# A change to a kernel

A Trainium2 kernel in Tile. Each change is traced through the code before it is run; then its result is given, and at the end why.

## The inputs

From the reference program:

~~~python
kernel_name = 'mk_gnn_preln_d4_gnn_r16_f88f90'
~~~

The reference program's inputs, by name, type and shape:

~~~text
x: float32 [6250, 128]
src: int32 [206250]
dst: int32 [206250]
edge_weight: float32 [206250]
L0_gnn_W1: float32 [128, 128]
L0_gnn_b1: float32 [128]
L0_gnn_W2: float32 [128, 128]
L0_gnn_b2: float32 [128]
L1_gnn_Wl: float32 [128, 128]
L1_gnn_bl: float32 [128]
L1_gnn_Wr: float32 [128, 128]
L1_gnn_gn_weight: float32 [128]
L1_gnn_gn_bias: float32 [128]
L1_gnn_mean_scale: float32 [128]
L2_gnn_x_clique: float32 [3125, 128]
L2_gnn_W: float32 [128, 128]
L2_gnn_b: float32 [128]
L3_gnn_W_in: float32 [128, 128]
L3_gnn_b_in: float32 [128]
L3_gnn_W_msg: float32 [128, 128]
L3_gnn_W_ih: float32 [384, 128]
L3_gnn_b_ih: float32 [384]
L3_gnn_W_hh: float32 [384, 128]
L3_gnn_b_hh: float32 [384]
L3_gnn_W_out: float32 [128, 128]
L3_gnn_b_out: float32 [128]
~~~

## The kernel

This version passes the check below. Parts that the changes do not touch are left out, as marked.

~~~python
from contextlib import ExitStack
import concourse.bass as bass
import concourse.tile as tile
from concourse import mybir
from concourse._compat import with_exitstack
from concourse.masks import make_identity
F32 = mybir.dt.float32
I32 = mybir.dt.int32
BF16 = mybir.dt.bfloat16
AF = mybir.ActivationFunctionType
ALU = mybir.AluOpType
DVE = mybir.EngineType.DVE
P = 128
D = 128
N = 6250
NB = -(-N // P)
NR = N - (NB - 1) * P
NPAD = NB * P
# ... lines 19 to 22 left out
NQ = 3125
# ... lines 24 to 27 left out
GB = 4
# ... lines 29 to 31 left out
def general(ctx: ExitStack, tc: tile.TileContext, a: dict, out: bass.AP):
    nc = tc.nc
    const = ctx.enter_context(tc.tile_pool(name="const", bufs=1))
    state = ctx.enter_context(tc.tile_pool(name="state", bufs=1))
    small = ctx.enter_context(tc.tile_pool(name="small", bufs=3))
    dram = ctx.enter_context(tc.tile_pool(name="dram", bufs=1, space=bass.MemoryType.DRAM))
    psum = ctx.enter_context(tc.tile_pool(name="psum", bufs=2, space=bass.MemoryType.PSUM))
# ... lines 39 to 46 left out
    before = const.tile([P, P], F32, name="before")
    nc.vector.tensor_scalar(before, iota_f, iota_p, None, op0=ALU.is_gt)
# ... lines 49 to 58 left out
    with tc.tile_pool(name="sort", bufs=1) as sort, tc.tile_pool(name="scan", bufs=2) as scan:
# ... lines 60 to 67 left out
        src, clique = pay1[:, :, 0].bitcast(I32), pay2[:, :, 0].bitcast(I32)
        dst = load_edges(sort, a["dst"], I32, -1, "dst")
        nc.vector.tensor_copy(src, load_edges(scan, a["src"], I32, -1, "run"))
# ... lines 71 to 77 left out
        def place(key, pay, row, blocks):
# ... lines 79 to 132 left out
            slot_i, tile_i = slot.bitcast(I32), hi.bitcast(I32)
# ... lines 134 to 136 left out
            nc.vector.scalar_tensor_tensor(row, bits, float(NT), tile_i,
                                           op0=ALU.mult, op1=ALU.add)
        def scatter(table, blank_dma, row, pay, edges, key):
            sync = mybir.DependencyInfo(mybir.DependencyClass.Sync, mybir.DependencyReason.DATA)
            dmas = []
            for c in range(NC):
                n = P if c < EC else EL
                s = nc.gpsimd.indirect_dma_start(
                    out=table, out_offset=bass.IndirectOffsetOnAxis(ap=row[:n, c : c + 1], axis=0),
                    in_=pay[:n, c, :], in_offset=None)
                tc.declare_no_dep(s.ins, group=key, reason="each edge has a row of its own")
                tc.add_to_no_dep_group(key, s.ins)
                tc.add_manual_dep(s.ins, blank_dma.ins.name, sync, reason="over the blank table")
                dmas.append(s)
            back = nc.sync.dma_start(edges, table.rearrange("(p t) k -> p t k", p=P))
            for s in dmas:
                tc.add_manual_dep(back.ins, s.ins.name, sync, reason="every row")
        row1 = sort.tile([P, NC], I32, name="row1")
        row2 = sort.tile([P, NC], I32, name="row2")
        place(dst, pay1, row1, blocks1)
        scatter(table1, blank1, row1, pay1, edges1, "rows1")
        place(src, pay2, row2, blocks2)
        scatter(table2, blank2, row2, pay2, edges2, "rows2")
    def weights(name, k=D, n=D):
        t = const.tile([k, n], F32, name=name)
        nc.scalar.dma_start(t, a[name])
        return t
    w1, w2, wl, wr, wc = (weights(n) for n in ("W1T", "W2T", "WlT", "WrT", "WcT"))
    w_in, w_msg, w_out = (weights(n) for n in ("W_inT", "W_msg", "W_outT"))
    w_ih, w_hh = weights("W_ihT", D, 3 * D), weights("W_hhT", D, 3 * D)
    b12, bl, b_out = weights("b12", 2), weights("bl", 1), weights("b_out", 1)
    b_in, b_ih, b_hh = weights("b_in", D, 1), weights("b_ih", D, 3), weights("b_hh", D, 3)
    b_rz = const.tile([P, 2], F32, name="b_rz")
    nc.vector.tensor_add(b_rz, b_ih[:, :2], b_hh[:, :2])
    def row_everywhere(name):
        t = const.tile([P, D], F32, name=name)
        nc.scalar.dma_start(t, a[name].to_broadcast([P, D]))
        return t
    mean_scale, gn_weight = row_everywhere("mean_scale"), row_everywhere("gn_weight")
    gn_bias, bc = row_everywhere("gn_bias"), row_everywhere("bc")
    b_res = const.tile([P, D], F32, name="b_res")
    nc.vector.tensor_add(b_res, gn_bias, bc)
    work = ctx.enter_context(tc.tile_pool(name="work", bufs=2))
    ring = ctx.enter_context(tc.tile_pool(name="ring", bufs=6))
    late = ctx.enter_context(tc.tile_pool(name="late", bufs=1))
    agg = late.tile([P, NPAD], F32, name="agg")
    agg2 = late.tile([P, NPAD], F32, name="agg2")
    other = late.tile([P, NPAD], F32, name="other")
    deg1 = late.tile([P, NB], F32, name="deg1")
    deg2 = late.tile([P, NB], F32, name="deg2")
    def rows(table, g, nb):
        return table[g * P : (g + nb) * P, :].rearrange("(b p) f -> p b f", p=P)
    def bcast(t, nb):
        return t[:, None, :].to_broadcast([P, nb, D])
    def flat(t):
        return t.rearrange("p b f -> p (b f)")
    def norm(g, nb, table):
        stats = small.tile([P, GB, 6], F32, name="stats")
        mv = small.tile([P, GB, 2], F32, name="mv")
# ... lines 196 to 198 left out
        std = small.tile([P, GB], F32, name="std")
        nc.vector.tensor_scalar(std[:, :nb], mv[:, :nb, 1], EPS, None, op0=ALU.add)
        nc.scalar.activation(std[:, :nb], std[:, :nb], AF.Sqrt)
        rstd = small.tile([P, GB], F32, name="rstd")
        nc.vector.reciprocal(rstd[:, :nb], std[:, :nb])
        shift = small.tile([P, GB], F32, name="shift")
# ... lines 205 to 209 left out
        if table is not None:
            nc.sync.dma_start(rows(table, g, nb), h[:, g : g + nb, :])
    def gather(tag, table, edges, blocks, acc, weighted, deg):
        nc.vector.memset(acc, 0.0)
        if deg is not None:
            nc.vector.memset(deg, 0.0)
        at = []
        for s in range(NST):
            if s % 4 == 0:
                _, at = nc.values_load_multi_w_load_instructions(
                    blocks[0:1, s : s + 4], engines=[DVE], min_val=0, max_val=NB - 1,
                    skip_runtime_bounds_check_because="counts of the blocks' starts, 1 to NB, less 1")
            rows_g = ring.tile([P, 2, D], F32, name="rows_g")
            hot = ring.tile([P, 2, P], F32, name="hot")
            for k in range(2):
                t = 2 * s + k
                nc.gpsimd.indirect_dma_start(
                    out=rows_g[:, k, :], out_offset=None, in_=table,
                    in_offset=bass.IndirectOffsetOnAxis(ap=edges[:, t, 0:1].bitcast(I32), axis=0))
# ... lines 229 to 237 left out
            if deg is not None:
# ... lines 239 to 241 left out
            into = acc[:, bass.ds(b * P, P)]
            nc.vector.tensor_add(into, into, p[:, :P])
            if deg is not None:
                into = deg[:, bass.ds(b, 1)]
                nc.vector.tensor_add(into, into, p[:, P:])
    def transposed(g, nb):
        p = psum.tile([P, GB * P], F32, name="pT")
# ... lines 249 to 255 left out
    for g, nb in GROUPS:
        if g + nb < NB:
            nc.sync.dma_start(x[:, g : g + nb, :], rows(a["x"], g, nb))
        else:
            if nb > 1:
                nc.sync.dma_start(x[:, g : g + nb - 1, :], rows(a["x"], g, nb - 1))
            nc.sync.dma_start(x[:NR, NB - 1, :], a["x"][(NB - 1) * P :, :])
    node0 = dram.tile([NPAD, D], F32, name="node0")
    node1 = dram.tile([NPAD, D], F32, name="node1")
    node3 = dram.tile([NPAD, D], F32, name="node3")
    for g, nb in GROUPS:
        norm(g, nb, node0)
    gather("0", node0, edges1, blocks1, agg, True, None)
    for g, nb in GROUPS:
# ... lines 270 to 272 left out
        inter = work.tile([P, GB * P], F32, name="wa")
        nc.vector.tensor_mul(inter[:, :w], agg[:, cols], pt[:, :w])
        po = psum.tile([P, GB * P], F32, name="pA")
        for j in range(nb):
            o = po[:, j * D : (j + 1) * D]
            nc.tensor.matmul(o, agg[:, (g + j) * P : (g + j + 1) * P], w1, start=True, stop=False)
            nc.tensor.matmul(o, inter[:, j * P : (j + 1) * P], w2, start=False, stop=False)
            nc.tensor.matmul(o, ones[:2, :], b12, start=False, stop=True)
        full = work.tile([P, GB * P], F32, name="wb")
        nc.scalar.copy(full[:, :w], po[:, :w])
        leaky = work.tile([P, GB * P], F32, name="wc")
        nc.vector.scalar_tensor_tensor(leaky[:, :w], po[:, :w], 0.2, full[:, :w],
                                       op0=ALU.mult, op1=ALU.max)
        xg = flat(x[:, g : g + nb, :])
        nc.vector.tensor_add(xg, xg, leaky[:, :w])
        norm(g, nb, node1)
    gather("2", a["x_clique"], edges2, blocks2, agg2, False, deg2)
    inverse(deg2)
# ... lines 291 to 294 left out
    for g, nb in GROUPS:
        w = nb * P
        pt = transposed(g, nb)
        ht = work.tile([P, GB * P], F32, name="wa")
        nc.scalar.copy(ht[:, :w], pt[:, :w])
        pa = psum.tile([P, GB * D], F32, name="pA")
        pb = psum.tile([P, GB * D], F32, name="pB")
        mean = work.tile([P, GB * D], F32, name="wb")
        for j in range(nb):
            s = slice(j * D, (j + 1) * D)
            nc.tensor.matmul(pa[:, s], agg[:, (g + j) * P : (g + j + 1) * P], wl,
                             start=True, stop=True)
            nc.tensor.matmul(pb[:, s], ht[:, j * P : (j + 1) * P], wr, start=True, stop=False)
            nc.tensor.matmul(pb[:, s], ones[:1, :], bl, start=False, stop=True)
            nc.scalar.activation(mean[:, s], pa[:, s], AF.Copy, scale=deg1[:, g + j : g + j + 1])
        fg = flat(f[:, g : g + nb, :])
        nc.vector.tensor_add(fg, mean[:, :w], pb[:, :w])
        nc.scalar.activation(fg, fg, AF.Gelu)
        for j in range(nb):
            n = P if g + j < NB - 1 else NR
            nc.tensor.matmul(p_sum, ones[:n, :], f[:n, g + j, :], start=g + j == 0,
                             stop=g + j == NB - 1)
    center = const.tile([P, D], F32, name="center")
    nc.vector.scalar_tensor_tensor(center, p_sum, 1.0 / N, mean_scale, op0=ALU.mult, op1=ALU.mult)
    p_sq = psum.tile([P, D], F32, name="pS")
    for g, nb in GROUPS:
        w = nb * P
        nc.vector.tensor_sub(f[:, g : g + nb, :], f[:, g : g + nb, :], bcast(center, nb))
        sq = work.tile([P, GB, D], F32, name="wb")
        nc.scalar.activation(sq[:, :nb, :], f[:, g : g + nb, :], AF.Square)
        for j in range(nb):
            n = P if g + j < NB - 1 else NR
            nc.tensor.matmul(p_sq, ones[:n, :], sq[:n, j, :], start=g + j == 0,
                             stop=g + j == NB - 1)
    gain = const.tile([P, D], F32, name="gain")
    nc.vector.tensor_scalar(gain, p_sq, 1.0 / N, EPS, op0=ALU.mult, op1=ALU.add)
    nc.scalar.activation(gain, gain, AF.Sqrt)
    nc.vector.reciprocal(gain, gain)
    nc.vector.tensor_mul(gain, gain, gn_weight)
    hh = other
    for g, nb in GROUPS:
        cols = slice(g * P, (g + nb) * P)
        w = nb * P
        pa = psum.tile([P, GB * D], F32, name="pA")
        mean = work.tile([P, GB, D], F32, name="wb")
        for j in range(nb):
            s = slice(j * D, (j + 1) * D)
            nc.tensor.matmul(pa[:, s], agg2[:, (g + j) * P : (g + j + 1) * P], wc,
                             start=True, stop=True)
            nc.scalar.activation(mean[:, j, :], pa[:, s], AF.Copy, scale=deg2[:, g + j : g + j + 1])
        xg, hg, fg = (t[:, g : g + nb, :] for t in (x, h, f))
        nc.vector.tensor_mul(fg, fg, bcast(gain, nb))
        nc.gpsimd.tensor_tensor(hg, hg, bcast(b_res, nb), op=ALU.add)
        nc.vector.tensor_add(xg, xg, hg)
        nc.vector.tensor_add(fg, fg, mean[:, :nb, :])
        nc.vector.tensor_add(xg, xg, fg)
        norm(g, nb, None)
        pt = transposed(g, nb)
        ht = work.tile([P, GB * P], F32, name="wa")
        nc.vector.tensor_copy(ht[:, :w], pt[:, :w])
        ph = psum.tile([P, GB * P], F32, name="pB")
        nc.tensor.matmul(ph[:, :w], w_in, ht[:, :w], start=True, stop=True)
        nc.scalar.activation(hh[:, cols], ph[:, :w], AF.Identity, bias=b_in)
        pm = psum.tile([P, GB * D], F32, name="pA")
        for j in range(nb):
            nc.tensor.matmul(pm[:, j * D : (j + 1) * D], hh[:, (g + j) * P : (g + j + 1) * P],
                             w_msg, start=True, stop=True)
        msg = work.tile([P, GB, D], F32, name="wc")
        nc.vector.tensor_copy(flat(msg[:, :nb, :]), pm[:, :w])
        nc.sync.dma_start(rows(node3, g, nb), msg[:, :nb, :])
    gather("3", node3, edges1, blocks1, agg, False, None)
    for g, nb in GROUPS:
# ... lines 367 to 369 left out
        for i in range(2):
            pg = psum.tile([P, GB * P], F32, name="pA")
            c = slice(i * D, (i + 1) * D)
            nc.tensor.matmul(pg[:, :w], w_ih[:, c], agg[:, cols], start=True, stop=False)
            nc.tensor.matmul(pg[:, :w], w_hh[:, c], hh[:, cols], start=False, stop=True)
            gate = work.tile([P, GB * P], F32, name=("wa", "wb")[i])
            nc.scalar.activation(gate[:, :w], pg[:, :w], AF.Sigmoid, bias=b_rz[:, i : i + 1])
            gates.append(gate)
        r, z = gates
        p_in = psum.tile([P, GB * P], F32, name="pB")
        nc.tensor.matmul(p_in[:, :w], w_ih[:, 2 * D :], agg[:, cols], start=True, stop=True)
        p_hn = psum.tile([P, GB * P], F32, name="pB")
        nc.tensor.matmul(p_hn[:, :w], w_hh[:, 2 * D :], hh[:, cols], start=True, stop=True)
        nc.vector.scalar_tensor_tensor(r[:, :w], p_hn[:, :w], b_hh[:, 2:3], r[:, :w],
                                       op0=ALU.add, op1=ALU.mult)
        nc.vector.tensor_add(r[:, :w], r[:, :w], p_in[:, :w])
        new = work.tile([P, GB * P], F32, name="wc")
        nc.scalar.activation(new[:, :w], r[:, :w], AF.Tanh, bias=b_ih[:, 2:3])
        rest = hh[:, cols]
        nc.vector.tensor_sub(rest, rest, new[:, :w])
        nc.vector.tensor_mul(rest, rest, z[:, :w])
        nc.vector.tensor_add(new[:, :w], new[:, :w], rest)
        po = psum.tile([P, GB * D], F32, name="pT")
        for j in range(nb):
            o = po[:, j * D : (j + 1) * D]
            nc.tensor.matmul(o, new[:, j * P : (j + 1) * P], w_out, start=True, stop=False)
            nc.tensor.matmul(o, ones[:1, :], b_out, start=False, stop=True)
        xg = flat(x[:, g : g + nb, :])
        nc.vector.tensor_add(xg, xg, po[:, :w])
        if g + nb < NB:
            nc.sync.dma_start(rows(out, g, nb), x[:, g : g + nb, :])
        else:
            if nb > 1:
                nc.sync.dma_start(rows(out, g, nb - 1), x[:, g : g + nb - 1, :])
            nc.sync.dma_start(out[(NB - 1) * P :, :], x[:NR, NB - 1, :])
WN = 2
KW = WN * NB
SB = 2
SW = SB * P
STRIPS = [(k, min(SB, NB - k * SB)) for k in range(-(-NB // SB))]
NS = len(STRIPS)
TW = 16
TI = 4
NQB = -(-NQ // P)
PW = 4
CB = 4
CHUNKS = [(c, min(CB, NB - c * CB)) for c in range(-(-NB // CB))]
NCH = len(CHUNKS)
# ... lines 418 to 429 stand in the diff
    nc.vector.tensor_copy(identh, ident)
    ones = const.tile([P, P], F32, name="f_ones")
    nc.vector.memset(ones, 1.0)
    node0 = const.tile([P, NS], F32, name="f_node0")
    nc.gpsimd.iota(node0, pattern=[[SW, NS]], base=0, channel_multiplier=WN,
                   allow_small_or_imprecise_dtypes=True)
    def weights(name, k=D, n=D):
        t = const.tile([k, n], F32, name="f_" + name)
        nc.scalar.dma_start(t, a[name])
        return t
    w1, w2, wl, wr, wc = (weights(n) for n in ("W1T", "W2T", "WlT", "WrT", "WcT"))
    w_in, w_msg, w_out = (weights(n) for n in ("W_inT", "W_msg", "W_outT"))
    w_ih, w_hh = weights("W_ihT", D, 3 * D), weights("W_hhT", D, 3 * D)
    b12, bl, b_out = weights("b12", 2), weights("bl", 1), weights("b_out", 1)
    b_in, b_ih, b_hh = weights("b_in", D, 1), weights("b_ih", D, 3), weights("b_hh", D, 3)
    b_rz = const.tile([P, 2], F32, name="f_b_rz")
    nc.vector.tensor_add(b_rz, b_ih[:, :2], b_hh[:, :2])
    def row_everywhere(name):
        t = const.tile([P, D], F32, name="f_" + name)
        nc.scalar.dma_start(t, a[name].to_broadcast([P, D]))
        return t
    mean_scale, gn_weight = row_everywhere("mean_scale"), row_everywhere("gn_weight")
    gn_bias, bc = row_everywhere("gn_bias"), row_everywhere("bc")
    b_res = const.tile([P, D], F32, name="f_b_res")
    nc.vector.tensor_add(b_res, gn_bias, bc)
    cnt_d = dram.tile([NCH, P, CB, NB * P], BF16, name="cnt_d")
# ... lines 456 to 462 stand in the diff
        return table[g * P : (g + nb) * P, :].rearrange("(b p) f -> p b f", p=P)
    def flat(t):
        return t.rearrange("p b f -> p (b f)")
    def load_x(t, g, nb):
        if g + nb < NB:
            nc.sync.dma_start(t[:, :nb, :], rows(a["x"], g, nb))
        else:
            nc.vector.memset(t[96:, nb - 1, :], 0.0)
            if nb > 1:
                nc.sync.dma_start(t[:, : nb - 1, :], rows(a["x"], g, nb - 1))
            nc.sync.dma_start(t[:NR, nb - 1, :], a["x"][(NB - 1) * P :, :])
    def norm(xs, hs, nb):
        stats = small.tile([P, CB, 6], F32, name="f_stats")
        mv = small.tile([P, CB, 2], F32, name="f_mv")
# ... lines 477 to 479 left out
        std = small.tile([P, CB], F32, name="f_std")
        nc.vector.tensor_scalar(std[:, :nb], mv[:, :nb, 1], EPS, None, op0=ALU.add)
        nc.scalar.activation(std[:, :nb], std[:, :nb], AF.Sqrt)
        rstd = small.tile([P, CB], F32, name="f_rstd")
        nc.vector.reciprocal(rstd[:, :nb], std[:, :nb])
        shift = small.tile([P, CB], F32, name="f_shift")
        nc.vector.scalar_tensor_tensor(shift[:, :nb], mv[:, :nb, 0], -1.0, rstd[:, :nb],
                                       op0=ALU.mult, op1=ALU.mult)
        for j in range(nb):
            nc.scalar.activation(hs[:, j, :], xs[:, j, :], AF.Relu,
                                 bias=shift[:, j : j + 1], scale=rstd[:, j : j + 1])
    def split(eng, parts, src, rest):
        eng.tensor_copy(parts[0], src)
# ... lines 493 to 498 stand in the diff
        keep = pool("keep", 1)
        psum = bx.enter_context(tc.tile_pool(name="b_psum", bufs=1, space=bass.MemoryType.PSUM))
        smp = keep.tile([P, NSMP], mybir.dt.int16, name="smp")
        with tc.tile_pool(name="b_first", bufs=1) as first:
            smp_i = first.tile([P, NSMP], I32, name="smp_i")
            with nc.allow_non_contiguous_dma(reason="every 128th edge, once"):
                nc.sync.dma_start(smp_d, a["dst"].rearrange("(s o) -> s o", o=1)[::P, :])
            nc.sync.dma_start(smp_i, smp_d.rearrange("s o -> o s").to_broadcast([P, NSMP]))
# ... lines 507 to 513 left out
        with tc.tile_pool(name="b_x", bufs=3) as xpool:
            for g, nb in GROUPS:
                xs = xpool.tile([P, GB, D], F32, name="xs")
                load_x(xs, g, nb)
                norm(xs, h0[:, g : g + nb, :], nb)
        pay, hot, work = pool("pay", 2), pool("hot", 2), pool("work", 2)
        cnts, turned, once = pool("cnts", 3), pool("turned", 2), pool("once", 1)
        col = {n: a[n].rearrange("(e o) -> e o", o=1) for n in ("src", "dst", "edge_weight")}
        def fetch(t, name, idx):
            nc.gpsimd.indirect_dma_start(out=t, out_offset=None, in_=col[name],
                                         in_offset=bass.IndirectOffsetOnAxis(ap=idx, axis=0))
        def prepare(k):
            n0 = node0[:, k : k + 1]
            junk = once.tile([P, NSMP], BF16, name="junk")
            r = small.tile([P, 1], F32, name="r")
            nc.vector.tensor_scalar(junk, smp, n0, None, op0=ALU.is_lt, op1=ALU.add, accum_out=r)
            at = small.tile([P, 1], F32, name="at")
            nc.vector.tensor_scalar(at, r, 1.0, 0.0, op0=ALU.subtract, op1=ALU.max)
            nc.vector.tensor_scalar(at, at, float(P), float(E - P), op0=ALU.mult, op1=ALU.min)
            at_i = small.tile([P, 1], I32, name="at_i")
            nc.vector.tensor_copy(at_i, at)
            line = pay.tile([P, P], I32, name="line")
            fetch(line, "dst", at_i)
            less = pay.tile([P, P], F32, name="less")
            nc.vector.tensor_scalar(less, line, n0, None, op0=ALU.is_lt)
            c = small.tile([P, 1], F32, name="c")
            nc.vector.tensor_reduce(c, less, axis=mybir.AxisListType.X, op=ALU.add)
            off_i = small.tile([P, 1], I32, name="off_i")
            nc.vector.tensor_scalar(off_i, at, c, float(E - P), op0=ALU.add, op1=ALU.min)
            dst = pay.tile([P, P], I32, name="dst")
            src = pay.tile([P, P], I32, name="src")
            wgt = pay.tile([P, P], F32, name="wgt")
            fetch(dst, "dst", off_i)
            fetch(src, "src", off_i)
            fetch(wgt, "edge_weight", off_i)
            vals = pay.tile([P, 5, P], BF16, name="vals")
            dl = pay.tile([P, P], F32, name="dl")
            nc.vector.tensor_scalar(dl, dst, n0, None, op0=ALU.subtract)
            same = pay.tile([P, P], BF16, name="same")
            for i in range(WN):
                nc.vector.tensor_scalar(same, dl, float(i), None, op0=ALU.is_equal, op1=ALU.add,
                                        accum_out=deg[:, k, i : i + 1])
            sb = pay.tile([P, P], I32, name="sb")
            nc.vector.tensor_scalar(sb, src, 7, None, op0=ALU.arith_shift_right)
            nc.vector.scalar_tensor_tensor(vals[:, 1, :], dl, float(NB), sb,
                                           op0=ALU.mult, op1=ALU.add)
            sl = pay.tile([P, P], I32, name="sl")
            nc.vector.tensor_scalar(sl, src, P - 1, None, op0=ALU.bitwise_and)
            nc.vector.tensor_copy(vals[:, 0, :], sl)
            rest = pay.tile([P, P], F32, name="rest")
            split(nc.gpsimd, [vals[:, i, :] for i in (2, 3, 4)], wgt, rest)
            pv = psum.tile([P, 5, P], BF16, name="pX", bufs=2)
            for i in range(5):
                nc.tensor.transpose(pv[:, i, :], vals[:, i, :], identh)
            by_edge = pay.tile([P, 5, P], BF16, name="by_edge")
            nc.scalar.copy(by_edge, pv)
            return by_edge
        def count(k, nb, by_edge):
            mats = [cnts.tile([P, NB, P], BF16, name="cnt") for _ in range(nb)]
            for t0 in range(0, nb * P // WN, TW):
                tq = TW // TI
                def at(i, n):
                    v = by_edge[:, i, t0 : t0 + TW].rearrange("p (q o t) -> p q o t", o=1, t=TI)
                    return v.to_broadcast([P, tq, n, TI])
                def count_up(n):
                    return iota[:, None, :n, :].to_broadcast([P, tq, n, TI])
# ... lines 580 to 586 left out
                for q in range(0, TW, PW):
                    pc = psum.tile([P, PW * KW], F32, name="pC", bufs=2)
                    pw = psum.tile([P, PW * KW], F32, name="pW", bufs=2)
# ... lines 590 to 595 left out
                                             start=j == 0, stop=j == 2)
                    n0 = (t0 + q) * WN
                    nn = PW * WN
                    def by_block(p):
                        return p.rearrange("p (n b) -> p b n", b=NB)
                    nc.scalar.copy(mats[n0 // P][:, :, n0 % P : n0 % P + nn], by_block(pc))
                    nc.scalar.copy(edge_w[:, :, n0 : n0 + nn], by_block(pw))
# ... lines 603 to 608 stand in the diff
                    n = min(8, NB - q)
                    pt = psum.tile([P, 8, P], BF16, name="pX", bufs=2)
                    for i in range(n):
                        nc.tensor.transpose(pt[:, i, :], mats[j][:, q + i, :], identh)
                    tt = turned.tile([P, 8, P], BF16, name="tt")
                    nc.vector.tensor_copy(tt[:, :n, :], pt[:, :n, :])
                    for c in range(q // CB, -(-(q + n) // CB)):
                        m = min(CB, NB - c * CB)
                        i = c * CB - q
                        nc.sync.dma_start(cntT_d[c, :, g, : m * P], flat(tt[:, i : i + m, :]))
        def layer0(k, nb):
            g, w = k * SB, nb * P
# ... lines 621 to 624 left out
            agg = work.tile([P, SW], F32, name="agg")
            nc.scalar.copy(agg[:, :w], pl[:, :w])
# ... lines 627 to 629 left out
            inter = work.tile([P, SW], F32, name="inter")
            nc.vector.tensor_mul(inter[:, :w], agg[:, :w], pt[:, :w])
            po = psum.tile([P, SW], F32, name="pD")
            for j in range(nb):
                s = slice(j * P, (j + 1) * P)
                nc.tensor.matmul(po[:, s], agg[:, s], w1, start=True, stop=False)
                nc.tensor.matmul(po[:, s], inter[:, s], w2, start=False, stop=False)
                nc.tensor.matmul(po[:, s], ones[:2, :], b12, start=False, stop=True)
            full = work.tile([P, SW], F32, name="full")
            nc.scalar.copy(full[:, :w], po[:, :w])
            nc.vector.scalar_tensor_tensor(full[:, :w], po[:, :w], 0.2, full[:, :w],
                                           op0=ALU.mult, op1=ALU.max)
            xs = work.tile([P, SB, D], F32, name="xs0")
            load_x(xs, g, nb)
            nc.vector.tensor_add(flat(xs[:, :nb, :]), flat(xs[:, :nb, :]), full[:, :w])
            h1 = work.tile([P, SB, D], F32, name="h1")
# ... lines 646 to 655 stand in the diff
                nc.tensor.transpose(pt[:, j * P : (j + 1) * P], h1[:, j, :], ident)
            ht = work.tile([P, SW], F32, name="ht0")
            nc.scalar.copy(ht[:, :w], pt[:, :w])
            pf = psum.tile([P, SW], F32, name="pD")
            for j in range(nb):
                s = slice(j * P, (j + 1) * P)
                nc.tensor.matmul(pf[:, s], ht[:, s], wr, start=True, stop=False)
                nc.tensor.matmul(pf[:, s], ones[:1, :], bl, start=False, stop=True)
            fs = work.tile([P, SB, D], F32, name="fs")
            nc.scalar.copy(flat(fs[:, :nb, :]), pf[:, :w])
            nc.sync.dma_start(rows(f_d, g, nb), fs[:, :nb, :])
        ready = [prepare(0)]
        for k, nb in STRIPS:
            if k + 1 < NS:
                ready.append(prepare(k + 1))
            count(k, nb, ready.pop(0))
            layer0(k, nb)
        nc.sync.dma_start(deg_d.rearrange("s p w -> p s w"), deg)
        found = small.tile([P, 1], F32, name="found")
        nc.vector.tensor_reduce(found, deg, axis=mybir.AxisListType.XY, op=ALU.add)
        p_all = psum.tile([1, 1], F32, name="pL")
# ... lines 677 to 726 stand in the diff
        n = min(NQ - g * P, nb * P)
        if n < nb * P:
            nc.sync.dma_start(xq[:, nb - 1, :], a["x_clique"][NQ - 1 :, :].to_broadcast([P, D]))
        if n >= P:
# ... lines 731 to 739 stand in the diff
    last_rows = late.tile([P, P], F32, name="last_rows")
    nc.vector.tensor_copy(last_rows, last_row.to_broadcast([P, P]))
    p_last = psum.tile([P, D], F32, name="pS")
# ... lines 743 to 753 stand in the diff
        pa = psum.tile([P, CB * D], F32, name="pA")
        for j in range(nb):
            s = slice(j * D, (j + 1) * D)
            nc.tensor.matmul(pa[:, s], agg[:, s], wl, start=True, stop=True)
        for j in range(nb):
            nc.vector.scalar_tensor_tensor(f[:, g + j, :], pa[:, j * D : (j + 1) * D],
                                           inv1[:, g + j : g + j + 1], f[:, g + j, :],
                                           op0=ALU.mult, op1=ALU.add)
        fg = flat(f[:, g : g + nb, :])
        nc.scalar.activation(fg, fg, AF.Gelu)
        for j in range(nb):
            n = P if g + j < NB - 1 else NR
            nc.tensor.matmul(p_sum, ones[:n, :], f[:n, g + j, :], start=g + j == 0,
                             stop=g + j == NB - 1)
    center = late.tile([P, D], F32, name="center")
    nc.vector.scalar_tensor_tensor(center, p_sum, 1.0 / N, mean_scale, op0=ALU.mult, op1=ALU.mult)
    inv2 = late.tile([P, NB], F32, name="inv2")
    by_source = deg2.rearrange("p d s -> p s d")
    nc.vector.tensor_reduce(inv2, by_source, axis=mybir.AxisListType.X, op=ALU.add)
    nc.vector.tensor_scalar(inv2, inv2, 1.0, None, op0=ALU.max)
    nc.vector.reciprocal(inv2, inv2)
    to_last = late.tile([P, NB], F32, name="to_last")
    nc.vector.tensor_reduce(to_last, by_source[:, :, NQB:], axis=mybir.AxisListType.X, op=ALU.add)
    nc.vector.tensor_mul(to_last, to_last, inv2)
    def bcast(t, nb):
        return t[:, None, :].to_broadcast([P, nb, D])
    p_sq = psum.tile([P, D], F32, name="pS")
    for g, nb in GROUPS:
        nc.vector.tensor_sub(f[:, g : g + nb, :], f[:, g : g + nb, :], bcast(center, nb))
        sq = work.tile([P, GB, D], F32, name="wb")
        nc.scalar.activation(sq[:, :nb, :], f[:, g : g + nb, :], AF.Square)
        for j in range(nb):
            n = P if g + j < NB - 1 else NR
            nc.tensor.matmul(p_sq, ones[:n, :], sq[:n, j, :], start=g + j == 0,
                             stop=g + j == NB - 1)
    gain = late.tile([P, D], F32, name="gain")
    nc.vector.tensor_scalar(gain, p_sq, 1.0 / N, EPS, op0=ALU.mult, op1=ALU.add)
# ... lines 791 to 797 stand in the diff
        cols = slice(g * P, g * P + w)
        agg = work.tile([P, CB * P], F32, name="wa")
        nc.scalar.copy(agg[:, :w], acc[:, :w])
        pa = psum.tile([P, CB * D], F32, name="pA")
# ... lines 802 to 818 stand in the diff
        for j in range(nb):
            nc.tensor.transpose(pt[:, j * P : (j + 1) * P], h[:, j, :], ident)
        ht = work.tile([P, CB * P], F32, name="wc")
        nc.scalar.copy(ht[:, :w], pt[:, :w])
        ph = psum.tile([P, CB * P], F32, name="pB")
        nc.tensor.matmul(ph[:, :w], w_in, ht[:, :w], start=True, stop=True)
        nc.scalar.activation(hh[:, cols], ph[:, :w], AF.Identity, bias=b_in)
        pm = psum.tile([P, CB * D], F32, name="pT")
        for j in range(nb):
            nc.tensor.matmul(pm[:, j * D : (j + 1) * D], hh[:, (g + j) * P : (g + j + 1) * P],
# ... lines 829 to 837 stand in the diff
        agg = work.tile([P, CB * P], F32, name="wa")
        nc.scalar.copy(agg[:, :w], acc[:, :w])
        gates = []
        for i in range(2):
            pg = psum.tile([P, CB * P], F32, name="pA")
            s = slice(i * D, (i + 1) * D)
            nc.tensor.matmul(pg[:, :w], w_ih[:, s], agg[:, :w], start=True, stop=False)
            nc.tensor.matmul(pg[:, :w], w_hh[:, s], hh[:, cols], start=False, stop=True)
            gate = work.tile([P, CB * P], F32, name=("wb", "wc")[i])
            nc.scalar.activation(gate[:, :w], pg[:, :w], AF.Sigmoid, bias=b_rz[:, i : i + 1])
            gates.append(gate)
        r, z = gates
        p_in = psum.tile([P, CB * P], F32, name="pB")
        nc.tensor.matmul(p_in[:, :w], w_ih[:, 2 * D :], agg[:, :w], start=True, stop=True)
        p_hn = psum.tile([P, CB * P], F32, name="pT")
        nc.tensor.matmul(p_hn[:, :w], w_hh[:, 2 * D :], hh[:, cols], start=True, stop=True)
        nc.vector.scalar_tensor_tensor(r[:, :w], p_hn[:, :w], b_hh[:, 2:3], r[:, :w],
                                       op0=ALU.add, op1=ALU.mult)
        nc.vector.tensor_add(r[:, :w], r[:, :w], p_in[:, :w])
        new = work.tile([P, CB * P], F32, name="wd")
        nc.scalar.activation(new[:, :w], r[:, :w], AF.Tanh, bias=b_ih[:, 2:3])
        keep_h = hh[:, cols]
        nc.vector.tensor_sub(keep_h, keep_h, new[:, :w])
        nc.vector.tensor_mul(keep_h, keep_h, z[:, :w])
        nc.vector.tensor_add(new[:, :w], new[:, :w], keep_h)
        po = psum.tile([P, CB * D], F32, name="pA")
        for j in range(nb):
# ... lines 865 to 878 stand in the diff
        flag = keep.tile([1, 1], I32, name="flag")
        fast(tc, a, out, flag)
        found = nc.values_load(flag[0:1, 0:1], min_val=0, max_val=2 * E,
                               skip_runtime_bounds_check_because="a count of edges, each at most twice")
        with tc.If(found != E):
            general(tc, a, out)
def kernel(**inputs):
# ... lines 886 to 889 left out
    arrays = {
        "x": v["x"],
        "src": v["src"],
        "dst": v["dst"],
        "edge_weight": v["edge_weight"],
        "W1T": v["L0_gnn_W1"].T,
        "W2T": v["L0_gnn_W2"].T,
        "b12": np.stack([v["L0_gnn_b1"], v["L0_gnn_b2"]]),
        "WlT": v["L1_gnn_Wl"].T,
        "WrT": v["L1_gnn_Wr"].T,
        "bl": v["L1_gnn_bl"][None, :],
        "gn_weight": v["L1_gnn_gn_weight"][None, :],
        "gn_bias": v["L1_gnn_gn_bias"][None, :],
        "mean_scale": v["L1_gnn_mean_scale"][None, :],
        "x_clique": v["L2_gnn_x_clique"],
        "WcT": v["L2_gnn_W"].T,
        "bc": v["L2_gnn_b"][None, :],
        "W_inT": v["L3_gnn_W_in"].T,
        "b_in": v["L3_gnn_b_in"][:, None],
        "W_msg": v["L3_gnn_W_msg"],
        "W_ihT": v["L3_gnn_W_ih"].T,
        "b_ih": v["L3_gnn_b_ih"].reshape(3, D).T,
        "W_hhT": v["L3_gnn_W_hh"].T,
        "b_hh": v["L3_gnn_b_hh"].reshape(3, D).T,
        "W_outT": v["L3_gnn_W_out"].T,
        "b_out": v["L3_gnn_b_out"][None, :],
# ... lines 916 to 927 left out
~~~

## The check

Each version is built for the chip and then run in the instruction-level simulator with its race detector on. The run must end, and the outputs must be finite and agree with the reference within bounds. A version can fail by a data race, a semaphore race, a deadlock, NaN or inf, wrong values, a read of memory that it has not written, or a refusal by the build. The simulator fills memory that was never written with NaN and refuses most reads of bytes that still belong to an earlier tile. Tile gives a tile its slot at its first write; tiles of one tag take their slots in the order in which the code first writes them, while other ready work may be reordered; a deadlock over slots is found when the kernel is built.

## Change 1, to the kernel above

~~~diff
--- before.py
+++ after.py
@@ -418,12 +418,14 @@
 KB = 7
 KQ = 5
 NSMP = -(-E // P)
+F32R = mybir.dt.float32r
 @with_exitstack
 def fast(ctx: ExitStack, tc: tile.TileContext, a: dict, out: bass.AP, flag: bass.AP):
     nc = tc.nc
     const = ctx.enter_context(tc.tile_pool(name="f_const", bufs=1))
     dram = ctx.enter_context(tc.tile_pool(name="f_dram", bufs=1, space=bass.MemoryType.DRAM))
     small = ctx.enter_context(tc.tile_pool(name="f_small", bufs=3))
+    deg2 = const.tile([P, NB, NB], F32, name="f_deg2")
     ident = const.tile([P, P], F32, name="f_ident")
     make_identity(nc, ident)
     identh = const.tile([P, P], BF16, name="f_identh")
@@ -456,7 +458,8 @@
     cntT_d = dram.tile([NCH, P, NQB, CB * P], BF16, name="cntT_d")
     u_d = dram.tile([NPAD, D], F32, name="u_d")
     f_d = dram.tile([NPAD, D], F32, name="f_d")
-    h_d = dram.tile([NPAD, 3 * D], BF16, name="h_d")
+    h_d = dram.tile([NPAD, 2 * D], F32R, name="h_d")
+    x_d = dram.tile([NPAD, D], F32, name="x_d")
     smp_d = dram.tile([NSMP, 1], I32, name="smp_d")
     deg_d = dram.tile([NS, P, WN], F32, name="deg_d")
     def rows(table, g, nb):
@@ -493,6 +496,9 @@
         eng.tensor_tensor(rest, src, parts[0], op=ALU.subtract)
         eng.tensor_copy(parts[1], rest)
         eng.tensor_tensor(parts[2], rest, parts[1], op=ALU.subtract)
+    def halves(eng, parts, src):
+        eng.tensor_copy(parts[0], src)
+        eng.tensor_tensor(parts[1], src, parts[0], op=ALU.subtract)
     with ExitStack() as bx:
         def pool(name, bufs):
             return bx.enter_context(tc.tile_pool(name="b_" + name, bufs=bufs))
@@ -603,6 +609,19 @@
             for j in range(nb):
                 g = k * SB + j
                 nc.sync.dma_start(cnt_d[g // CB, :, g % CB, :], flat(mats[j]))
+                for b0, b1 in ((0, 25), (25, NB)):
+                    s0 = once.tile([P, 25, P // 2], BF16, name="s0")[:, : b1 - b0]
+                    s1 = once.tile([P, 25, P // 4], F32, name="s1")[:, : b1 - b0]
+                    m, n = mats[j][:, b0:b1], P // 2
+                    nc.gpsimd.tensor_tensor(s0, m[:, :, :n], m[:, :, n:], op=ALU.add)
+                    n //= 2
+                    nc.gpsimd.tensor_tensor(s1, s0[:, :, :n], s0[:, :, n:], op=ALU.add)
+                    while n > 2:
+                        n //= 2
+                        nc.gpsimd.tensor_tensor(s1[:, :, :n], s1[:, :, :n], s1[:, :, n : 2 * n],
+                                                op=ALU.add)
+                    nc.gpsimd.tensor_tensor(deg2[:, g, b0:b1], s1[:, :, 0], s1[:, :, 1],
+                                            op=ALU.add)
                 if g >= NQB:
                     continue
                 for q in range(0, NB, 8):
@@ -646,10 +665,8 @@
             norm(xs, h1, nb)
             nc.gpsimd.tensor_tensor(xs[:, :nb, :], xs[:, :nb, :], h1[:, :nb, :], op=ALU.add)
             nc.sync.dma_start(rows(u_d, g, nb), xs[:, :nb, :])
-            parts = work.tile([P, SB, 3, D], BF16, name="parts")
-            rest = work.tile([P, SB, D], F32, name="rest0")
-            split(nc.gpsimd, [parts[:, :nb, i, :] for i in range(3)], h1[:, :nb, :],
-                  rest[:, :nb, :])
+            parts = work.tile([P, SB, 2, D], F32R, name="parts")
+            halves(nc.gpsimd, [parts[:, :nb, i, :] for i in range(2)], h1[:, :nb, :])
             nc.sync.dma_start(rows(h_d, g, nb), parts[:, :nb].rearrange("p b i f -> p b (i f)"))
             pt = psum.tile([P, SW], F32, name="pD")
             for j in range(nb):
@@ -677,50 +694,51 @@
         nc.tensor.matmul(p_all, found, ones[:, :1], start=True, stop=True)
         nc.vector.tensor_copy(flag, p_all)
     late = ctx.enter_context(tc.tile_pool(name="f_late", bufs=1))
-    split_pool = ctx.enter_context(tc.tile_pool(name="f_parts", bufs=2))
-    ring = ctx.enter_context(tc.tile_pool(name="f_ring", bufs=5))
+    ring = ctx.enter_context(tc.tile_pool(name="f_ring", bufs=3))
+    wide = ctx.enter_context(tc.tile_pool(name="f_wide", bufs=2))
     work = ctx.enter_context(tc.tile_pool(name="f_work", bufs=2))
     psum = ctx.enter_context(tc.tile_pool(name="f_psum", bufs=1, space=bass.MemoryType.PSUM))
-    def dense(parts, table, by_node, seen=None):
+    def dense(parts, table, by_node):
+        last, step, dve = (NB, KB, 4) if by_node else (NQB, KQ, 3)
         for c, nb in CHUNKS:
             w = nb * P
             acc = psum.tile([P, CB * P], F32, name="acc", bufs=2)
-            last = NB if by_node else NQB
-            step = KB if by_node else KQ
             for q in range(0, last, step):
                 if by_node:
                     t = ring.tile([P, CB, KB, P], BF16, name="ring")
                     nc.sync.dma_start(
                         t[:, :nb].rearrange("p b k n -> p b (k n)"),
                         table[c, :, :nb, q * P : (q + KB) * P])
+                    t = t[:, :nb].rearrange("p b k n -> p k b n")
                 else:
-                    t = ring.tile([P, KQ, CB * P], BF16, name="ring")
-                    nc.sync.dma_start(t[:, :, :w], table[c, :, q : q + KQ, :w])
+                    t = ring.tile([P, KQ, CB, P], BF16, name="ring")
+                    nc.sync.dma_start(t[:, :, :nb].rearrange("p k b n -> p k (b n)"),
+                                      table[c, :, q : q + KQ, :w])
+                    t = t[:, :, :nb]
+                some = wide.tile([P, 4, CB, P], F32R, name="some")
+                others = wide.tile([P, 3, CB, P], F32R, name="others")
+                nc.vector.tensor_copy(some[:, :dve, :nb], t[:, :dve])
+                nc.scalar.copy(others[:, : step - dve, :nb], t[:, dve:])
                 for i in range(step):
-                    rhs = t[:, :nb, i, :] if by_node else t[:, i, :w]
-                    for j in range(3):
+                    rhs = some[:, i, :nb] if i < dve else others[:, i - dve, :nb]
+                    for j in range(2):
                         nc.tensor.matmul(acc[:, :w], parts[:, q + i, j, :], rhs,
-                                         start=q + i + j == 0, stop=q + i + j == last + 1)
-                if seen is not None:
-                    seen(c, nb, q, t)
+                                         start=q + i + j == 0, stop=q + i + j == last)
             yield c, nb, acc
-    h_parts = split_pool.tile([P, NB, 3, D], BF16, name="parts")
+    h_parts = late.tile([P, NB, 2, D], F32R, name="parts")
     for g, nb in GROUPS:
         nc.sync.dma_start(h_parts[:, g : g + nb].rearrange("p b i f -> p b (i f)"),
                           rows(h_d, g, nb))
     fh = late.tile([P, NPAD], F32, name="fh")
     f = fh.rearrange("p (b f) -> p b f", f=D)
-    x = late.tile([P, NB, D], F32, name="x_late")
     for g, nb in GROUPS:
         nc.sync.dma_start(f[:, g : g + nb, :], rows(f_d, g, nb))
-        nc.sync.dma_start(x[:, g : g + nb, :], rows(u_d, g, nb))
     inv1 = late.tile([P, NS * SB], F32, name="inv1")
     with nc.allow_non_contiguous_dma(reason="one number for each node, once"):
         nc.sync.dma_start(inv1, deg_d.rearrange("s p w -> (s p w)").rearrange("(b p) -> p b", p=P))
     nc.vector.tensor_scalar(inv1, inv1, 1.0, None, op0=ALU.max)
     nc.vector.reciprocal(inv1, inv1)
-    deg2 = late.tile([P, NB, NB], F32, name="deg2")
-    q_parts = split_pool.tile([P, NQB, 3, D], BF16, name="parts")
+    q_parts = late.tile([P, NQB, 2, D], F32R, name="q_parts")
     for g in range(0, NQB, GB):
         nb = min(GB, NQB - g)
         xq = work.tile([P, GB, D], F32, name="xq")
@@ -731,9 +749,7 @@
             nc.sync.dma_start(xq[:, : n // P, :], rows(a["x_clique"], g, n // P))
         if n % P:
             nc.sync.dma_start(xq[: n % P, nb - 1, :], a["x_clique"][NQ - n % P :, :])
-        rest = work.tile([P, GB, D], F32, name="rest")
-        split(nc.gpsimd, [q_parts[:, g : g + nb, i, :] for i in range(3)], xq[:, :nb, :],
-              rest[:, :nb, :])
+        halves(nc.gpsimd, [q_parts[:, g : g + nb, i, :] for i in range(2)], xq[:, :nb, :])
     last_row = late.tile([P, 1], F32, name="last_row")
     with nc.allow_non_contiguous_dma(reason="one row, once"):
         nc.sync.dma_start(last_row, a["x_clique"][NQ - 1 :, :].rearrange("o f -> f o"))
@@ -743,11 +759,8 @@
     nc.tensor.matmul(p_last, last_rows, wc, start=True, stop=True)
     last_out = late.tile([P, D], F32, name="last_out")
     nc.scalar.copy(last_out, p_last)
-    def sources(c, nb, q, t):
-        nc.vector.tensor_reduce(deg2[:, c * CB : c * CB + nb, q : q + KB], t[:, :nb],
-                                axis=mybir.AxisListType.X, op=ALU.add)
     p_sum = psum.tile([P, D], F32, name="pS")
-    for c, nb, acc in dense(h_parts, cnt_d, True, sources):
+    for c, nb, acc in dense(h_parts, cnt_d, True):
         g, w = c * CB, nb * P
         agg = work.tile([P, CB * P], F32, name="wa")
         nc.scalar.copy(agg[:, :w], acc[:, :w])
@@ -791,7 +804,7 @@
     nc.scalar.activation(gain, gain, AF.Sqrt)
     nc.vector.reciprocal(gain, gain)
     nc.vector.tensor_mul(gain, gain, gn_weight)
-    m_parts = split_pool.tile([P, NB, 3, D], BF16, name="parts")
+    m_parts = late.tile([P, NB, 2, D], F32R, name="parts")
     hh = fh
     for c, nb, acc in dense(q_parts, cntT_d, False):
         g, w = c * CB, nb * P
@@ -802,17 +815,20 @@
         for j in range(nb):
             s = slice(j * D, (j + 1) * D)
             nc.tensor.matmul(pa[:, s], agg[:, s], wc, start=True, stop=True)
-        xg, fg = x[:, g : g + nb, :], f[:, g : g + nb, :]
+        x = work.tile([P, CB, D], F32, name="x")
+        xg, fg = x[:, :nb, :], f[:, g : g + nb, :]
+        nc.sync.dma_start(xg, rows(u_d, g, nb))
         nc.gpsimd.tensor_tensor(xg, xg, bcast(b_res, nb), op=ALU.add)
         nc.vector.tensor_mul(fg, fg, bcast(gain, nb))
         nc.vector.tensor_add(xg, xg, fg)
         for j in range(nb):
-            nc.vector.scalar_tensor_tensor(x[:, g + j, :], pa[:, j * D : (j + 1) * D],
-                                           inv2[:, g + j : g + j + 1], x[:, g + j, :],
+            nc.vector.scalar_tensor_tensor(x[:, j, :], pa[:, j * D : (j + 1) * D],
+                                           inv2[:, g + j : g + j + 1], x[:, j, :],
                                            op0=ALU.mult, op1=ALU.add)
-            nc.vector.scalar_tensor_tensor(x[:, g + j, :], last_out,
-                                           to_last[:, g + j : g + j + 1], x[:, g + j, :],
+            nc.vector.scalar_tensor_tensor(x[:, j, :], last_out,
+                                           to_last[:, g + j : g + j + 1], x[:, j, :],
                                            op0=ALU.mult, op1=ALU.add)
+        nc.sync.dma_start(rows(x_d, g, nb), xg)
         h = work.tile([P, CB, D], F32, name="wb")
         norm(xg, h, nb)
         pt = psum.tile([P, CB * P], F32, name="pT")
@@ -829,9 +845,7 @@
                              w_msg, start=True, stop=True)
         msg = work.tile([P, CB, D], F32, name="wd")
         nc.scalar.copy(flat(msg[:, :nb, :]), pm[:, :w])
-        rest = work.tile([P, CB, D], F32, name="rest")
-        split(nc.vector, [m_parts[:, g : g + nb, i, :] for i in range(3)], msg[:, :nb, :],
-              rest[:, :nb, :])
+        halves(nc.vector, [m_parts[:, g : g + nb, i, :] for i in range(2)], msg[:, :nb, :])
     for c, nb, acc in dense(m_parts, cnt_d, True):
         g, w = c * CB, nb * P
         cols = slice(g * P, g * P + w)
@@ -865,14 +879,16 @@
             o = po[:, j * D : (j + 1) * D]
             nc.tensor.matmul(o, new[:, j * P : (j + 1) * P], w_out, start=True, stop=False)
             nc.tensor.matmul(o, ones[:1, :], b_out, start=False, stop=True)
-        xg = flat(x[:, g : g + nb, :])
+        x = work.tile([P, CB, D], F32, name="x")
+        nc.sync.dma_start(x[:, :nb, :], rows(x_d, g, nb))
+        xg = flat(x[:, :nb, :])
         nc.vector.tensor_add(xg, xg, po[:, :w])
         if g + nb < NB:
-            nc.sync.dma_start(rows(out, g, nb), x[:, g : g + nb, :])
+            nc.sync.dma_start(rows(out, g, nb), x[:, :nb, :])
         else:
             if nb > 1:
-                nc.sync.dma_start(rows(out, g, nb - 1), x[:, g : g + nb - 1, :])
-            nc.sync.dma_start(out[(NB - 1) * P :, :], x[:NR, NB - 1, :])
+                nc.sync.dma_start(rows(out, g, nb - 1), x[:, : nb - 1, :])
+            nc.sync.dma_start(out[(NB - 1) * P :, :], x[:NR, nb - 1, :])
 def gnn_kernel(tc: tile.TileContext, a: dict, out: bass.AP):
     nc = tc.nc
     with tc.tile_pool(name="flag", bufs=1) as keep:
~~~

### Trace

1. The diff, hunk by hunk.
 - `F32R` is named. `deg2` [P, 49, 49] F32 moves into `f_const`.
 - `h_d` becomes [NPAD, 256] F32R, and `x_d` [NPAD, 128] F32 is new.
 - `halves` is added: two parts, no `rest`.
 - `count` gains a GpSimd tree sum of `mats[j]` into `deg2`, through `s0` and `s1` in `once`.
 - `layer0`: `parts` becomes [P, 2, 2, 128] F32R and is stored to `h_d` by `nc.sync`.
 - Late pools: `f_parts` goes, `f_ring` drops to 3 buffers, and `f_wide` (2) holds `some` and `others`.
 - `dense` widens the BF16 counts to F32R and issues two products per block.
 - `h_parts` and `m_parts` share the tag `parts` in `late`; `q_parts` has its own tag.
 - `x` becomes a `work` tile, loaded from `u_d`, stored to `x_d` and loaded again for the output.

2. Does the new `deg2` hold the old numbers? `by_block(pc)` gives `mats[j]` the axes (source lane, source block b, node n). It went to `cnt_d[g // CB, :, g % CB, :]`, and the removed callback reduced over n into `deg2[p, destination block, source block]`. The new write is `deg2[:, g, b0:b1]`, the same indices. Tree widths: `s0` adds columns 0..63 to 64..127; `s1` adds 0..31 to 32..63; the loop runs n = 16, 8, 4, 2; the last add takes columns 0 and 1. All 128 columns are counted once. The ranges 0..25 and 25..49 cover 49 blocks, the second with 24 rows of the 25-row tile. The sums stand before `if g >= NQB: continue`, so g = 0, 24 and 48 are all written. The indices close.

3. Can those adds race or use an illegal memory? All operands are SBUF, which GpSimd may access. The in-place add `s1[:, :, :n]` reads and writes the same lower elements, and its upper input is disjoint. Each core works on its own 16 partitions, so no cross-core read arises. The `once` tags have one slot; each new `s0` waits for the preceding reader, which depends on nothing later. No cycle.

4. Are the accumulation flags right? By node, last = 49, step = 7, and q = 0, 7, ..., 42. The first product has q + i + j = 0 and starts. The final pair has q + i = 48, j = 0 then 1, sums 48 and 49, so only the last stops. The other table has last = 25, step = 5, final q + i = 24, sum 25 at j = 1. Sum 0 occurs once. The group closes properly in one 2 KiB bank of 512 F32 columns.

5. Does the widening cover each block? By node, `some` takes k = 0..3 and `others` k = 4..6. Otherwise `some` takes 0..2 and `others` 3..4. In the last chunk nb = 1, w = 128; all reads are `[:, i, :nb]`, the part just written. Both producers write F32R from BF16 counts. The ring view `p b k n -> p k b n` keeps the partition axis first. Closed.

6. Could the shared tag `parts` deadlock? `h_parts` is filled before the first dense pass and last read in it. `m_parts` is first written in the second pass, which reads `q_parts`. With one slot, that write waits for the first pass only. `q_parts` is separate, so no circular wait.

7. Late space: `parts` 50,176; `q_parts` 25,600; `fh` 25,088; ring 3 × 7,168 = 21,504; `some` 16,384; `others` 12,288; six `work` tags at 4,096 = 24,576. That is 175,616 bytes. Constants with `deg2` are near 23,000 and the small late tiles near 3,000, giving about 202,000 against about 212,800. It fits on the printed lines. The first phase grows by 9,604 + 3,200 + 3,200 less about 1,024; its total cannot be formed, since the `hot` tiles and others are left out.

8. Who writes `x` before it is read? `nc.sync.dma_start(xg, rows(u_d, g, nb))` fills nb blocks before `b_res` is added, and `u_d` was stored for all strips. `rows(x_d, g, nb)` is stored after both per-block additions, then read in the third pass through a tracked DRAM tile. In the last chunk g = 48, nb = 1, and the output reads `x[:NR, 0, :]` with NR = 106. Closed.

9. Are the transfers of F32R legal? In `layer0`, `nc.sync.dma_start(rows(h_d, g, nb), parts[:, :nb].rearrange(...))` has an F32R source and an F32R destination, and is issued from SP. Is equal dtype enough to make it a plain copy? The Trainium skill's page "DMA: Bandwidth & Descriptors" says a float32r source is read as float32, so a float32r destination always counts as a cast. It also says a cast belongs to the GpSimd (SWDGE) path only and that this is enforced at build time. Neither side is viewed as F32 here. The first strip, k = 0, already builds this instruction.

10. Does the load share the fault? `nc.sync.dma_start(h_parts[:, g : g + nb]..., rows(h_d, g, nb))` again has an F32R destination on SP, so it meets the same rule. The former table was BF16 to BF16, where no cast arose. `q_parts` and `m_parts` are written by compute engines, without this question.

11. Is precision a separate concern? `halves` keeps a rounded part and the rounded remainder, and the counts are small integers, so the two products carry nearly the whole value. No wrong value is shown.

12. Weighing: indices, flags, slots and the tree sum close. The fault found is the SP transfer into F32R destinations, met during the build on every schedule, before anything runs. The forecast is a refusal by the build; the remaining doubt is whether the builder treats two equal F32R dtypes as a cast exactly as the skill states.

Verdict before the run: the build refuses it (chance of passing: 23 in 100).

### Result

The version was refused by the build.

~~~text
ValueError: only gpsimd can initiate dmas that cast (dtypes that differ, or float32r to float32r), but attempted to cast in_=AP(tensor=Tile(name='parts_1572', shape=VecI64([128, 2, 2, 128]), dtype=dt.float32r, base_partition=0, manual_sbuf_range=None, manual_base_name=None, donated_from=None), offset=0, ap=[[512, 128], [256, 2], [1, 256]], const_val=None, runtime_checks=(), dep_tracking_offset=None) to out=AP(tensor=Tile(name='h_d_127', shape=VecI64([6272, 256]), dtype=dt.float32r, base_partition=0, manual_sbuf_range=None, manual_base_name=None, donated_from=None), offset=0, ap=[[256, 128], [32768, 2], [1, 256]], const_val=None, runtime_checks=(), dep_tracking_offset=None)
  line 941, in kernel: gnn_kernel(tc, aps, out)
  line 896, in gnn_kernel: fast(tc, a, out, flag)
  line 689, in fast: layer0(k, nb)
  line 670, in layer0: nc.sync.dma_start(rows(h_d, g, nb), parts[:, :nb].rearrange("p b i f -> p b (i f)"))
~~~

## Trying a fix

Step 9 already found this. The message names the store in `layer0`: `nc.sync.dma_start` from `parts_1572` to `h_d_127`, both float32r. The load of `h_parts` from `h_d`, named in step 10, has the same slip. Both transfers must be issued by GpSimd, which also keeps F32R on both sides.

~~~diff
--- before.py
+++ after.py
@@ -668,5 +668,5 @@
             parts = work.tile([P, SB, 2, D], F32R, name="parts")
             halves(nc.gpsimd, [parts[:, :nb, i, :] for i in range(2)], h1[:, :nb, :])
-            nc.sync.dma_start(rows(h_d, g, nb), parts[:, :nb].rearrange("p b i f -> p b (i f)"))
+            nc.gpsimd.dma_start(rows(h_d, g, nb), parts[:, :nb].rearrange("p b i f -> p b (i f)"))
             pt = psum.tile([P, SW], F32, name="pD")
             for j in range(nb):
@@ -728,5 +728,5 @@
     h_parts = late.tile([P, NB, 2, D], F32R, name="parts")
     for g, nb in GROUPS:
-        nc.sync.dma_start(h_parts[:, g : g + nb].rearrange("p b i f -> p b (i f)"),
+        nc.gpsimd.dma_start(h_parts[:, g : g + nb].rearrange("p b i f -> p b (i f)"),
                           rows(h_d, g, nb))
     fh = late.tile([P, NPAD], F32, name="fh")
~~~

Both float32r transfers are issued by the one engine that the message allows, and the matrix products still read tiles written as F32R. Tile tracks the store and the load through `h_d`, so their order holds. What remains is what the refusal hid: the space of the first phase, which step 7 could not total, and the late pools at about 202,000 bytes. Two rounded parts should be precise enough. A pass is more likely than not. Chance of passing: 80 in 100.

The patched version was refused by the build.

~~~text
ValueError: Not enough space for pool "b_once" with 9.40625 kb per partition, max_allocated=0 in MemoryType.SB. There was 1.0625 kb per partition left
  Pool allocated at kernel.py:504
  line 941, in kernel: gnn_kernel(tc, aps, out)
  line 894, in gnn_kernel: with tc.tile_pool(name="flag", bufs=1) as keep:
~~~

### A second try, on top of the first

The first fault is gone: `layer0` builds, and the space fault that step 7 left open now shows. Pool `b_once` needs 9.40625 kb, 9,632 bytes, with 1.0625 kb, 1,088 bytes, left; 8,544 are missing. Change 1 put `s0` and `s1`, 3,200 bytes each, into `once`, and `deg2`, 49 × 49 × 4 = 9,604 bytes, into `f_const`, which is live beside all first-phase pools. Each block there needs only its own row of 49 sums, and `deg2` is read as a whole only late. A repair has to keep the table out of SBUF during the first phase. A row of 196 bytes in `once`, stored to a DRAM tile and loaded into `late`, frees about 9,400 bytes and keeps exact F32 sums. Dropping `s0` and `s1` alone would free only 6,400.

~~~diff
--- before.py
+++ after.py
@@ -426,5 +426,5 @@
     dram = ctx.enter_context(tc.tile_pool(name="f_dram", bufs=1, space=bass.MemoryType.DRAM))
     small = ctx.enter_context(tc.tile_pool(name="f_small", bufs=3))
-    deg2 = const.tile([P, NB, NB], F32, name="f_deg2")
+    deg2_d = dram.tile([NB, P, NB], F32, name="deg2_d")
     ident = const.tile([P, P], F32, name="f_ident")
     make_identity(nc, ident)
@@ -610,4 +610,5 @@
                 g = k * SB + j
                 nc.sync.dma_start(cnt_d[g // CB, :, g % CB, :], flat(mats[j]))
+                degs = once.tile([P, NB], F32, name="degs")
                 for b0, b1 in ((0, 25), (25, NB)):
                     s0 = once.tile([P, 25, P // 2], BF16, name="s0")[:, : b1 - b0]
@@ -621,6 +622,7 @@
                         nc.gpsimd.tensor_tensor(s1[:, :, :n], s1[:, :, :n], s1[:, :, n : 2 * n],
                                                 op=ALU.add)
-                    nc.gpsimd.tensor_tensor(deg2[:, g, b0:b1], s1[:, :, 0], s1[:, :, 1],
+                    nc.gpsimd.tensor_tensor(degs[:, b0:b1], s1[:, :, 0], s1[:, :, 1],
                                             op=ALU.add)
+                nc.sync.dma_start(deg2_d[g], degs)
                 if g >= NQB:
                     continue
@@ -739,4 +741,6 @@
     nc.vector.tensor_scalar(inv1, inv1, 1.0, None, op0=ALU.max)
     nc.vector.reciprocal(inv1, inv1)
+    deg2 = late.tile([P, NB, NB], F32, name="deg2")
+    nc.sync.dma_start(deg2, deg2_d.rearrange("d p s -> p d s"))
     q_parts = late.tile([P, NQB, 2, D], F32R, name="q_parts")
     for g in range(0, NQB, GB):
~~~

With rows padded to 32 bytes, `b_once` needs 9,632 + 224 = 9,856 bytes and finds 1,088 + 9,632 = 10,720, so 864 stay free. All 49 slabs of `deg2_d` are stored, before the `if g >= NQB: continue` skip, and tracked into the load. The late total does not change, since `deg2` only moves from constants to `late`; step 7's estimate of about 202,000 bytes there is the main doubt, together with any unprinted pool after `b_once`. Chance of passing: 80 in 100.

The patched version passed the check.

The build accepts both float32r DMAs from GpSimd and the freed space, and the check passes; the patched version was not run on a chip. The patch cures both faults, for the check; it gives up the sums' stay in SBUF for a DRAM round trip. "must be issued by GpSimd" is too strong: float32 views of both ends leave a plain copy. So is "has to keep the table out of SBUF": moving constants first used late would free at least 8,704 bytes.

## Why change 1 failed

Two rules decide the case. Under the first, a transfer into float32r is a cast even from float32r, and casts belong to the GpSimd path; the Trainium skill's page "DMA: Bandwidth & Descriptors" states it. Before the change `h_d` and `parts` were both BF16, so SP made a plain copy.

The second rule is space: pools open at the same time must fit together in one SBUF partition, and a tile in `f_const` is counted in both phases of `fast`. Before the change the whole `deg2` was a tile of `late`, whose pool opens after the first-phase pools have closed, and `once` did not hold the tree's two partial sums. The change placed all three beside the counting pools. The cast was met while `layer0` was being written out, so its refusal hid the one over space.

On a chip. The build refuses this version, so no program exists and nothing reaches a chip.

The trace in hindsight. The forecast was right for the failing version, and by the true cause. Step 9 decided it; the doubt that step 12 kept, whether equal F32R dtypes count as a cast, is settled by the words "or float32r to float32r". Step 10 named the load as sharing the fault; the first build stopped before that load, so its own refusal was not seen.

Step 12 found one fault, but a second stood behind it, and its "the remaining doubt" was wrong to name the cast alone, since the first-phase total was still open. Step 7 had counted the growth of the first phase, 9,604 + 3,200 + 3,200 less 1,024, or 14,980 bytes, and said that the total could not be formed from the printed lines. The second build answered that open question: `b_once` was 8,544 bytes short. The late estimate of step 7 recounts to 175,616 bytes for the large tiles, and the patched version, with `deg2` moved to `late`, fits.

To carry over. When a change gives a tile or DRAM table the dtype float32r, check every DMA that touches it: from any engine but GpSimd, a float32r destination is a cast and is refused even when the source is float32r; issue it from GpSimd or, for the two transfers through `h_d` here, view both ends as float32. When a tile moves into a pool that spans phases, count it in each phase, and treat a total that cannot be formed as an open risk.
